# Gated causal cross-attention and int8-rounded LoRA feed-forward, both with residuals

A Trainium2 kernel in raw Bass, and a series of changes to it. Each change is traced through the code, then its result is given.

The kernel runs two phases over 32 batches with every engine in its own instruction list. The attention phase has 64 steps, each taking eight heads of one batch; beside the loads on SP, four slot lists (layer-norm roots and probability scaling on Pool, exponentials and high parts on ACT, masking, low parts and residuals on DVE, all matmuls and transposes on PE) are skewed by three steps around a loop of seven trips of eight steps. The feed-forward phase has eight groups of four batches, also software-pipelined around a short loop whose first and last calls are written out on ACT, DVE and PE. SBUF buffers alternate by the parity of the step, batch, pair or group, and eight one-bank PSUM tensors are reused throughout. Only semaphores order the engines against each other, with awaited counts computed from the loop register and the position in the loop body.

## The inputs

The reference program's inputs, by name, type and shape:

~~~text
x: float32 [32, 128, 128]
ctx_1024: float32 [32, 128, 128]
mask_BxS2_bf0: bool [32, 128]
g_xattn: float32 [1]
g_ffn: float32 [1]
L0_xattn_Wq: float32 [128, 1024]
L0_xattn_Wk: float32 [128, 1024]
L0_xattn_Wv: float32 [128, 1024]
L0_xattn_Wo: float32 [1024, 128]
L0_xattn_bo: float32 [128]
L0_ffn_W_fc: float32 [512, 128]
L0_ffn_b_fc: float32 [512]
L0_ffn_A_fc: float32 [16, 128]
L0_ffn_B_fc: float32 [512, 16]
L0_ffn_W_proj: float32 [128, 512]
L0_ffn_b_proj: float32 [128]
L0_ffn_A_proj: float32 [16, 512]
L0_ffn_B_proj: float32 [128, 16]
~~~

## The kernel

This version passes the check below.

~~~python
from contextlib import ExitStack
import concourse.bass as bass
import concourse.mybir as mybir
import numpy as np
F32 = mybir.dt.float32
F32R = mybir.dt.float32r
ALU = mybir.AluOpType
ACT = mybir.ActivationFunctionType
AX = mybir.AxisListType
RMAX = bass.bass_isa.ReduceOp.max
P = 128
BATCHES, HEADS, DH = 32, 16, 64
INNER = HEADS * DH
FF, RANK = 512, 16
CHUNKS = FF // P
SCALE = DH ** -0.5
EPS = 1e-5
FMAX = float(np.finfo(np.float32).max)
QMAX = 127.0
LORA_SCALE = 2.0
ROUND = 12582912.0
PAIRS = BATCHES // 2
STEP_HEADS = 8
STEPS = BATCHES * HEADS // STEP_HEADS
BODY = 8
LEAD = 3
JOBS = 14
JOB = ([("turn", 0), ("turn", 1)] + [("u", n) for n in range(4)] + [("v", 0), ("v", 1)]
       + [("u", n) for n in range(4, 8)] + [("v", 2), ("v", 3)])
SLOT_JOBS = [[0, 1, 2, 3], [4, 5, 6], [7, 8, 9], [10, 11, 12, 13]]
SPLITS = [n for n, (kind, _) in enumerate(JOB) if kind != "v"]
NSPLIT = len(SPLITS)
GROUPS = BATCHES // 4
def splits_before(n):
    return sum(m < n for m in SPLITS)
def exists(i, c, end=STEPS, per=BODY):
    return not isinstance(i, int) or 0 <= per * i + c < end
def reused(i, c):
    return not isinstance(i, int) or 2 * i + c >= 2
def build(nc, x, ctx, mask, g_xattn, g_ffn, Wq, Wk, Wv, Wo, bo, W_fc, b_fc, A_fc, B_fc, W_proj,
          b_proj, A_proj, B_proj, out):
    st = ExitStack()
    with st:
        def sb(name, shape, dt=F32):
            return st.enter_context(nc.sbuf_tensor(name, shape, dt))
        def sem(name):
            return st.enter_context(nc.semaphore(name))
        X = sb("X", [P, BATCHES * P])
        C = sb("C", [P, 2, 2 * P])
        maskb = sb("maskb", [P, BATCHES * P], mybir.dt.uint8)
        ident = sb("ident", [P, P])
        causal = sb("causal", [P, P])
        bias = sb("bias", [P, 2, P])
        xn = sb("xn", [P, 2, 2 * P])
        tT_hi = sb("tT_hi", [P, 2, 4 * P], F32R)
        tT_lo = sb("tT_lo", [P, 2, 4 * P], F32R)
        u_hi = sb("u_hi", [P, 2, HEADS, 2 * P], F32R)
        u_lo = sb("u_lo", [P, 2, HEADS, 2 * P], F32R)
        v = sb("v", [P, 2, 2, INNER])
        masked = sb("masked", [P, 2, STEP_HEADS, P])
        prob = sb("prob", [P, 2, STEP_HEADS, P])
        probT = sb("probT", [P, 2, STEP_HEADS, P])
        headT = sb("headT", [P, 2, 4 * P])
        rowmax = sb("rowmax", [P, 2, STEP_HEADS])
        negmax = sb("negmax", [P, 2, STEP_HEADS])
        rowsum = sb("rowsum", [P, 2, STEP_HEADS])
        invsum = sb("invsum", [P, 2, STEP_HEADS])
        stats = sb("stats", [P, 4, 6])
        meanvar = sb("meanvar", [P, 4, 2])
        rstd = sb("rstd", [P, 4])
        power = sb("power", [P, 4])
        M_hi = sb("M_hi", [P, HEADS, P], F32R)
        M_lo = sb("M_lo", [P, HEADS, P], F32R)
        Wv_raw = sb("Wv_raw", [P, INNER])
        Wv_hi = sb("Wv_hi", [P, INNER], F32R)
        Wv_lo = sb("Wv_lo", [P, INNER], F32R)
        Wo_sb = sb("Wo_sb", [P, INNER // P, P])
        gates = sb("gates", [P, 2])
        gbias = sb("gbias", [P, 2, P])
        Wf = sb("Wf", [P, 2, FF])
        Wt = sb("Wt", [P, 2, FF])
        W1_hi = sb("W1_hi", [P, FF], F32R)
        W1_lo = sb("W1_lo", [P, FF], F32R)
        W2T = sb("W2T", [P, CHUNKS, P])
        bfc = sb("bfc", [P, CHUNKS])
        Afc = sb("Afc", [RANK, P])
        Apr = sb("Apr", [RANK, FF])
        Bfc = sb("Bfc", [P, CHUNKS, RANK])
        Bpr = sb("Bpr", [P, RANK])
        BT = sb("BT", [RANK, FF + P])
        wabs = sb("wabs", [P, 6])
        wall = sb("wall", [P, 2])
        wscale = sb("wscale", [P, 4])
        Wq_sb, Wk_sb = (probT[:, n].rearrange("p h j -> p (h j)") for n in range(2))
        WqT, WkT = (prob[:, n] for n in range(2))
        hid = v[:, :].rearrange("p a b (f t) -> p a (b f) t", f=2)
        xn2 = masked[:, :].rearrange("p a (b c) j -> p a b (c j)", b=2)[:, :, 0]
        yout = masked[:, :].rearrange("p a (b c) j -> p a b (c j)", b=2)[:, :, 1]
        x2T_hi = u_hi[:, 0, 0:4].rearrange("p (a b) t -> p a (b t)", a=2)
        x2T_lo = u_lo[:, 0, 0:4].rearrange("p (a b) t -> p a (b t)", a=2)
        S0, S1, T0, T1, J0, J1, OB, YB = (
            st.enter_context(nc.psum_tensor(n, [P, 512], F32))
            for n in ("S0", "S1", "T0", "T1", "J0", "J1", "OB", "YB"))
        score_bank, turn_bank, job_bank = (S0, S1), (T0, T1), (J0, J1)
        (ld_wq, ld_wk, ld_x0, ld_c0, ld_x1, ld_c1, ld_mask, ld_wv, ld_wo, ld_bias, ld_gate, ld_ffn,
         ld_lora) = (sem(n) for n in (
             "ld_wq", "ld_wk", "ld_x0", "ld_c0", "ld_x1", "ld_c1", "ld_mask", "ld_wv", "ld_wo",
             "ld_bias", "ld_gate", "ld_ffn", "ld_lora"))
        (ident_set, consts_set, w_turned, wqT_ready, wkT_ready, m_ready, m_hi_ready, m_lo_ready,
         wv_hi_ready, wv_lo_ready, gates_ready, wo_ready, gbias_ready, bT_turned, bT_ready,
         lora_ready, wprep, wmax_ready, wm_turned, w1_hi_ready, w12_ready) = (sem(n) for n in (
             "ident_set", "consts_set", "w_turned", "wqT_ready", "wkT_ready", "m_ready",
             "m_hi_ready", "m_lo_ready", "wv_hi_ready", "wv_lo_ready", "gates_ready", "wo_ready",
             "gbias_ready", "bT_turned", "bT_ready", "lora_ready", "wprep", "wmax_ready",
             "wm_turned", "w1_hi_ready", "w12_ready"))
        (scores_done, masked_done, negmax_done, exp_done, inv_done, prob_done, turned_done,
         probT0_done, probT1_done, heads_done, headT_done, y_done, x_done, bias_done, job_done,
         job_hi_done, job_lo_done, ln_stats, ln_rstd, ln_done, resid_done) = (sem(n) for n in (
             "scores_done", "masked_done", "negmax_done", "exp_done", "inv_done", "prob_done",
             "turned_done", "probT0_done", "probT1_done", "heads_done", "headT_done", "y_done",
             "x_done", "bias_done", "job_done", "job_hi_done", "job_lo_done", "ln_stats", "ln_rstd",
             "ln_done", "resid_done"))
        (f_stats, f_rstd, f_norm, f_turned, f_hi, f_lo, f_up, f_gelu, f_down, f_out, f_resid,
         stored0, stored1) = (sem(n) for n in (
             "f_stats", "f_rstd", "f_norm", "f_turned", "f_hi", "f_lo", "f_up", "f_gelu", "f_down",
             "f_out", "f_resid", "stored0", "stored1"))
        stored = (stored0, stored1)
        passed = sem("passed")
        block = st.enter_context(nc.Block())
        x_v = x.rearrange("b p d -> p b d")
        c_v = ctx.rearrange("b p d -> p b d")
        out_v = out.rearrange("b p d -> p b d")
        X_b = X[:, :].rearrange("p (b d) -> p b d", d=P)
        FIRST = 4
        @block.sync
        def _(sp):
            sp.dma_start(Wk_sb, Wk).then_inc(ld_wk, 16)
            def load_ctx(i, c):
                if c >= 2:
                    sp.wait_ge(job_done, JOBS * (2 * i + c - 2) + 2)
                sp.dma_start(C[:, c % 2, :].rearrange("p (b d) -> p b d", d=P),
                             c_v[:, bass.ds(4 * i + 2 * c, 2), :]).then_inc((ld_c0, ld_c1)[c % 2], 16)
            load_ctx(0, 0)
            sp.dma_start(maskb[:, :], mask.rearrange("(a b) j -> a (b j)", a=1)
                         .to_broadcast([P, BATCHES * P])).then_inc(ld_mask, 16)
            sp.dma_start(Wo_sb[:, :, :], Wo.rearrange("(q p) d -> p q d", p=P)).then_inc(ld_wo, 16)
            sp.dma_start(Wf[:, 0, :].rearrange("p (c d) -> p c d", d=P),
                         W_fc.rearrange("(c p) d -> p c d", p=P)).then_inc(ld_ffn, 16)
            sp.dma_start(Wf[:, 1, :], W_proj).then_inc(ld_ffn, 16)
            load_ctx(0, 1)
            sp.dma_start(X_b[:, FIRST:BATCHES], x_v[:, FIRST:BATCHES]).then_inc(ld_x1, 16)
            with sp.Fori(0, PAIRS // 2 - 1) as i:
                load_ctx(i, 2)
                load_ctx(i, 3)
            def store(i, c):
                sp.wait_ge(f_out, 2 * i + c + 1)
                sp.dma_start(out_v[:, bass.ds(8 * i + 4 * c, 4), :],
                             yout[:, c % 2].rearrange("p (b d) -> p b d", d=P))\
                    .then_inc(stored[c % 2], 16)
            with sp.Fori(0, GROUPS // 2) as i:
                store(i, 0)
                store(i, 1)
            sp.wait_ge(stored0, 16 * GROUPS // 2)
            sp.wait_ge(stored1, 16 * GROUPS // 2)
        @block.gpsimd
        def _(pool):
            pool.memset(ident[:, :], 0.0).then_inc(ident_set, 1)
            pool.memset(causal[:, :], 0.0).then_inc(consts_set, 1)
            pool.memset(power[:, :], -0.5).then_inc(consts_set, 1)
            pool.wait_ge(ident_set, 1)
            pool.affine_select(out=ident[:, :], in_=ident[:, :], compare_op=ALU.not_equal, fill=1.0,
                               base=0, pattern=[[-1, P]], channel_multiplier=1).then_inc(ident_set, 1)
            pool.wait_ge(consts_set, 1)
            pool.affine_select(out=causal[:, :], in_=causal[:, :], compare_op=ALU.is_ge, fill=-FMAX,
                               base=0, pattern=[[-1, P]], channel_multiplier=1).then_inc(consts_set, 1)
            pool.dma_start(gates[:, 0:1], g_xattn.rearrange("(a b) -> a b", a=1)
                           .to_broadcast([P, 1])).then_inc(ld_gate, 16)
            pool.dma_start(gates[:, 1:2], g_ffn.rearrange("(a b) -> a b", a=1)
                           .to_broadcast([P, 1])).then_inc(ld_gate, 16)
            pool.dma_start(gbias[:, 0, :], bo.rearrange("(a b) -> a b", a=1)
                           .to_broadcast([P, P])).then_inc(ld_bias, 16)
            pool.dma_start(gbias[:, 1, :], b_proj.rearrange("(a b) -> a b", a=1)
                           .to_broadcast([P, P])).then_inc(ld_bias, 16)
            pool.dma_start(Afc[:, :], A_fc).then_inc(ld_lora, 16)
            pool.dma_start(Apr[:, :], A_proj).then_inc(ld_lora, 16)
            pool.dma_start(Bfc[:, :, :], B_fc.rearrange("(c p) r -> p c r", p=P)).then_inc(ld_lora, 16)
            pool.dma_start(Bpr[:, :], B_proj).then_inc(ld_lora, 16)
            with nc.allow_non_contiguous_dma(reason="512 biases, once"):
                pool.dma_start(bfc[:, :], b_fc.rearrange("(c p) -> p c", p=P)).then_inc(ld_lora, 16)
            def pair_rstd(i, c):
                pool.wait_ge(ln_stats, 5 * (2 * i + c) + 5)
                mv = meanvar[:, 2 * (c % 2):2 * (c % 2) + 2, 1]
                pool.tensor_tensor(rstd[:, 2 * (c % 2):2 * (c % 2) + 2], mv, power[:, 0:2], ALU.pow)\
                    .then_inc(ln_rstd, 1)
            def pair_resid(i, c):
                pool.wait_ge(ln_done, 2 * i + c + 1)
                xp = X_b[:, bass.ds(4 * i + 2 * c, 2), :]
                pool.tensor_tensor(xp, xp, gbias[:, 0:1, :].to_broadcast([P, 2, P]), ALU.add)\
                    .then_inc(resid_done, 1)
            def normalise(i, c):
                for g in range(2):
                    pool.wait_ge(inv_done, 16 * i + 2 * c + g + 1)
                    pr = prob[:, c % 2, 4 * g:4 * g + 4, :]
                    pool.tensor_tensor(pr, pr, invsum[:, c % 2, 4 * g:4 * g + 4].unsqueeze(2)
                                       .to_broadcast([P, 4, P]), ALU.mult).then_inc(prob_done, 1)
            def slot(i, c):
                if c % 4 == 3 and exists(i, c // 4 + 2, PAIRS, 2):
                    pair_rstd(i, c // 4 + 2)
                if exists(i, c):
                    normalise(i, c)
                if c % 4 == 3 and exists(i, c // 4 + 2, PAIRS, 2):
                    pair_resid(i, c // 4 + 2)
            pool.wait_ge(consts_set, 3)
            pair_rstd(0, 0)
            pair_rstd(0, 1)
            pool.wait_ge(wprep, 6)
            pool.partition_all_reduce(wall[:, :], wabs[:, 4:6], P, RMAX).then_inc(wmax_ready, 1)
            pool.wait_ge(gbias_ready, 2)
            pair_resid(0, 0)
            pair_resid(0, 1)
            for c in range(LEAD):
                slot(0, c)
            with pool.Fori(0, STEPS // BODY - 1) as i:
                for c in range(LEAD, LEAD + BODY):
                    slot(i, c)
            for c in range(LEAD, BODY):
                slot(STEPS // BODY - 1, c)
            def group_rstd(i, c):
                pool.wait_ge(f_stats, 5 * (2 * i + c) + 5)
                pool.tensor_tensor(rstd[:, :], meanvar[:, :, 1], power[:, :], ALU.pow)\
                    .then_inc(f_rstd, 1)
            def group_resid(i, c):
                pool.wait_ge(f_norm, 2 * i + c + 1)
                xg = X_b[:, bass.ds(8 * i + 4 * c, 4), :]
                pool.tensor_tensor(xg, xg, gbias[:, 1:2, :].to_broadcast([P, 4, P]), ALU.add)\
                    .then_inc(f_resid, 1)
            with pool.Fori(0, GROUPS // 2) as i:
                for c in range(2):
                    group_rstd(i, c)
                    group_resid(i, c)
        @block.scalar
        def _(act):
            act.dma_start(Wq_sb, Wq).then_inc(ld_wq, 16)
            act.dma_start(X_b[:, 0:FIRST], x_v[:, 0:FIRST]).then_inc(ld_x0, 16)
            act.dma_start(Wv_raw[:, :], Wv).then_inc(ld_wv, 16)
            act.wait_ge(ld_gate, 32)
            act.activation(gates[:, :], gates[:, :], ACT.Tanh).then_inc(gates_ready, 1)
            for n in range(2):
                act.wait_ge(w_turned, n + 1)
                act.activation(WqT[:, 4 * n:4 * n + 4, :],
                               score_bank[n][:, :].rearrange("p (c d) -> p c d", d=P), ACT.Copy)\
                    .then_inc(wqT_ready, 1)
            act.wait_ge(ld_wv, 16)
            act.activation(Wv_hi[:, :], Wv_raw[:, :], ACT.Copy).then_inc(wv_hi_ready, 1)
            for n, bank in enumerate((J0, J1, OB, YB)):
                act.wait_ge(m_ready, n + 1)
                h0 = n % 2 + STEP_HEADS * (n // 2)
                act.activation(M_hi[:, h0:h0 + 7:2, :], bank[:, :].rearrange("p (h d) -> p h d", d=P),
                               ACT.Copy).then_inc(m_hi_ready, 1)
            def job_hi(i, c, n):
                kind, which = JOB[n]
                act.wait_ge(job_done, JOBS * (2 * i + c) + n + 1)
                par, bank = c % 2, job_bank[n % 2]
                if kind == "turn":
                    dst, src = tT_hi[:, par, 2 * P * which:2 * P * which + 2 * P], bank[:, 0:2 * P]
                elif kind == "u":
                    dst = u_hi[:, par, 2 * which:2 * which + 2, :]
                    src = bank[:, :].rearrange("p (h t) -> p h t", h=2)
                else:
                    dst = v[:, par, which // 2, 512 * (which % 2):512 * (which % 2) + 512]
                    src = bank[:, :]
                act.activation(dst, src, ACT.Copy).then_inc(job_hi_done, 1)
            def exps(i, c, g):
                act.wait_ge(negmax_done, 16 * i + 2 * c + g + 1)
                if c >= 2:
                    act.wait_ge(turned_done, 16 * i + 2 * (c - 2) + g + 1)
                for h in range(4 * g, 4 * g + 4):
                    e = act.activation(prob[:, c % 2, h, :], masked[:, c % 2, h, :], ACT.Exp,
                                       bias=negmax[:, c % 2, h:h + 1], scale=SCALE,
                                       accum_out=rowsum[:, c % 2, h:h + 1])
                e.then_inc(exp_done, 1)
            def probT_copy(i, c):
                act.wait_ge(turned_done, 16 * i + 2 * c + 1)
                if c >= 2:
                    act.wait_ge(heads_done, 8 * i + c - 1)
                act.activation(probT[:, c % 2, 0:4, :], T0[:, :].rearrange("p (h j) -> p h j", h=4),
                               ACT.Copy).then_inc(probT0_done, 1)
            def slot(i, c):
                jobs = SLOT_JOBS[c % 4] if exists(i, c // 4 + 1, PAIRS, 2) else []
                pn = c // 4 + 1
                if exists(i, c):
                    exps(i, c, 0)
                for n in jobs[0:1]:
                    job_hi(i, pn, n)
                if exists(i, c):
                    exps(i, c, 1)
                for n in jobs[1:2]:
                    job_hi(i, pn, n)
                if exists(i, c - 1):
                    probT_copy(i, c - 1)
                for n in jobs[2:]:
                    job_hi(i, pn, n)
            for n in range(JOBS):
                job_hi(0, 0, n)
            act.wait_ge(wm_turned, 1)
            act.activation(W1_hi[:, :], S0[:, :], ACT.Copy).then_inc(w1_hi_ready, 1)
            for c in range(LEAD):
                slot(0, c)
            with act.Fori(0, STEPS // BODY - 1) as i:
                for c in range(LEAD, LEAD + BODY):
                    slot(i, c)
            for c in range(LEAD, LEAD + BODY):
                slot(STEPS // BODY - 1, c)
            def turned_hi(i, c):
                act.wait_ge(f_turned, 2 * i + c + 1)
                act.activation(x2T_hi[:, c % 2], S0[:, :], ACT.Copy).then_inc(f_hi, 1)
            def gelu(i, c, f):
                act.wait_ge(f_up, 4 * (2 * i + c) + f + 1)
                if c >= 2:
                    act.wait_ge(f_down, 2 * i + c - 1)
                act.activation(hid[:, c % 2, f], turn_bank[f % 2][:, :], ACT.Gelu,
                               bias=bfc[:, f:f + 1]).then_inc(f_gelu, 1)
            def group(i, c):
                for f in range(CHUNKS):
                    if exists(i, c, GROUPS, 2):
                        gelu(i, c, f)
                if exists(i, c + 1, GROUPS, 2):
                    turned_hi(i, c + 1)
            act.wait_ge(ld_lora, 80)
            turned_hi(0, 0)
            group(0, 0)
            group(0, 1)
            with act.Fori(0, GROUPS // 2 - 2) as i:
                group(i, 2)
                group(i, 3)
            for c in (2, 3):
                group(GROUPS // 2 - 2, c)
        @block.vector
        def _(dve):
            def pair_stats(i, c):
                k = 5 * (2 * i + c)
                for r in range(2):
                    dve.bn_stats(stats[:, 2 * (c % 2) + r, :],
                                 X[:, bass.ds((4 * i + 2 * c + r) * P, P)]).then_inc(ln_stats, 1)
                dve.wait_ge(ln_stats, k + 2)
                dve.sem_inc(passed, 1)
                for r in range(2):
                    s = 2 * (c % 2) + r
                    dve.bn_aggr(meanvar[:, s, :], stats[:, s, :]).then_inc(ln_stats, 1)
                dve.wait_ge(ln_stats, k + 4)
                mv = meanvar[:, 2 * (c % 2):2 * (c % 2) + 2, 1]
                dve.tensor_scalar(mv, mv, EPS, None, ALU.add).then_inc(ln_stats, 1)
            def pair_norm(i, c):
                dve.wait_ge(ln_rstd, 2 * i + c + 1)
                for r in range(2):
                    s = 2 * (c % 2) + r
                    n = dve.tensor_scalar(xn[:, c % 2, P * r:P * r + P],
                                          X[:, bass.ds((4 * i + 2 * c + r) * P, P)],
                                          meanvar[:, s, 0:1], rstd[:, s:s + 1],
                                          ALU.subtract, ALU.mult)
                n.then_inc(ln_done, 1)
            def job_lo(i, c, n):
                kind, which = JOB[n]
                if kind == "v":
                    return
                dve.wait_ge(job_hi_done, JOBS * (2 * i + c) + n + 1)
                par, bank = c % 2, job_bank[n % 2]
                if kind == "turn":
                    cut = slice(2 * P * which, 2 * P * which + 2 * P)
                    dst, hi, src = tT_lo[:, par, cut], tT_hi[:, par, cut], bank[:, 0:2 * P]
                else:
                    cut = slice(2 * which, 2 * which + 2)
                    dst, hi = u_lo[:, par, cut, :], u_hi[:, par, cut, :]
                    src = bank[:, :].rearrange("p (h t) -> p h t", h=2)
                dve.tensor_tensor(dst, src, hi.bitcast(F32), ALU.subtract).then_inc(job_lo_done, 1)
            def batch_bias(i, c):
                dve.scalar_tensor_tensor(out=bias[:, c // 2 % 2, :],
                                         in0=maskb[:, bass.ds((4 * i + c // 2) * P, P)], scalar=-FMAX,
                                         in1=causal[:, :], op0=ALU.mult, op1=ALU.min)\
                    .then_inc(bias_done, 1)
            def mask_max(i, c, g):
                if g == 0:
                    dve.wait_ge(bias_done, 4 * i + c // 2 + 1)
                dve.wait_ge(scores_done, 16 * i + 2 * c + g + 1)
                if c >= 2:
                    dve.wait_ge(exp_done, 16 * i + 2 * (c - 2) + g + 1)
                dve.sem_inc(passed, 1)
                for n in range(4):
                    h = 4 * g + n
                    m = dve.tensor_tensor_reduce(masked[:, c % 2, h, :],
                                                 score_bank[g][:, n * P:n * P + P],
                                                 bias[:, c // 2 % 2, :], 1.0, -FMAX, ALU.add, ALU.max,
                                                 rowmax[:, c % 2, h:h + 1])
                m.then_inc(masked_done, 1)
                dve.wait_ge(masked_done, 16 * i + 2 * c + g + 1)
                cut = slice(4 * g, 4 * g + 4)
                dve.tensor_scalar(negmax[:, c % 2, cut], rowmax[:, c % 2, cut], -SCALE, None, ALU.mult)\
                    .then_inc(negmax_done, 1)
            def inverse(i, c, g):
                dve.wait_ge(exp_done, 16 * i + 2 * c + g + 1)
                cut = slice(4 * g, 4 * g + 4)
                dve.reciprocal(invsum[:, c % 2, cut], rowsum[:, c % 2, cut]).then_inc(inv_done, 1)
            def probT_copy(i, c):
                dve.wait_ge(turned_done, 16 * i + 2 * c + 2)
                if c >= 2:
                    dve.wait_ge(heads_done, 8 * i + c - 1)
                dve.tensor_copy(probT[:, c % 2, 4:8, :], T1[:, :].rearrange("p (h j) -> p h j", h=4))\
                    .then_inc(probT1_done, 1)
            def headT_copy(i, c):
                dve.wait_ge(heads_done, 8 * i + c + 1)
                dve.tensor_copy(headT[:, c % 2, :], OB[:, :]).then_inc(headT_done, 1)
            def add_y(i, c):
                dve.wait_ge(y_done, 8 * i + c + 1)
                dve.wait_ge(resid_done, 2 * i + c // 4 + 1)
                xb = X[:, bass.ds((4 * i + c // 2) * P, P)]
                dve.tensor_tensor(xb, YB[:, 0:P], xb, ALU.add).then_inc(x_done, 1)
            def slot(i, c):
                jobs = SLOT_JOBS[c % 4] if exists(i, c // 4 + 1, PAIRS, 2) else []
                pn = c // 4 + 1
                ln = c % 4 == 3 and exists(i, c // 4 + 2, PAIRS, 2)
                if exists(i, c) and c % 2 == 0:
                    batch_bias(i, c)
                if exists(i, c - 2):
                    headT_copy(i, c - 2)
                if exists(i, c):
                    mask_max(i, c, 0)
                if ln:
                    pair_stats(i, c // 4 + 2)
                for n in jobs[0:1]:
                    job_lo(i, pn, n)
                if exists(i, c):
                    mask_max(i, c, 1)
                if exists(i, c - 3) and c % 2 == 0:
                    add_y(i, c - 3)
                for n in jobs[1:2]:
                    job_lo(i, pn, n)
                if exists(i, c):
                    inverse(i, c, 0)
                if exists(i, c - 1):
                    probT_copy(i, c - 1)
                if exists(i, c):
                    inverse(i, c, 1)
                if ln:
                    pair_norm(i, c // 4 + 2)
                for n in jobs[2:]:
                    job_lo(i, pn, n)
            dve.wait_ge(ld_x0, 16)
            pair_stats(0, 0)
            for n in range(2):
                dve.wait_ge(w_turned, n + 3)
                dve.tensor_copy(WkT[:, 4 * n:4 * n + 4, :],
                                turn_bank[n][:, :].rearrange("p (c d) -> p c d", d=P))\
                    .then_inc(wkT_ready, 1)
            pair_norm(0, 0)
            pair_stats(0, 1)
            for n, bank in enumerate((J0, J1, OB, YB)):
                dve.wait_ge(m_hi_ready, n + 1)
                cut = slice(n % 2 + STEP_HEADS * (n // 2), n % 2 + STEP_HEADS * (n // 2) + 7, 2)
                dve.tensor_tensor(M_lo[:, cut, :], bank[:, :].rearrange("p (h d) -> p h d", d=P),
                                  M_hi[:, cut, :].bitcast(F32), ALU.subtract).then_inc(m_lo_ready, 1)
            dve.wait_ge(wv_hi_ready, 1)
            dve.tensor_tensor(Wv_lo[:, :], Wv_raw[:, :], Wv_hi[:, :].bitcast(F32), ALU.subtract)\
                .then_inc(wv_lo_ready, 1)
            pair_norm(0, 1)
            dve.wait_ge(gates_ready, 1)
            dve.wait_ge(ld_bias, 32)
            for n in range(2):
                dve.tensor_scalar(gbias[:, n, :], gbias[:, n, :], gates[:, n:n + 1], None, ALU.mult)\
                    .then_inc(gbias_ready, 1)
            dve.wait_ge(ld_wo, 16)
            dve.tensor_scalar(Wo_sb[:, :, :], Wo_sb[:, :, :], gates[:, 0:1], None, ALU.mult)\
                .then_inc(wo_ready, 1)
            dve.wait_ge(ld_ffn, 32)
            for n in range(2):
                dve.tensor_reduce(wabs[:, n:n + 1], Wf[:, n, :], AX.X, ALU.max).then_inc(wprep, 1)
                dve.tensor_reduce(wabs[:, 2 + n:3 + n], Wf[:, n, :], AX.X, ALU.min).then_inc(wprep, 1)
            dve.wait_ge(wprep, 4)
            for n in range(2):
                dve.scalar_tensor_tensor(out=wabs[:, 4 + n:5 + n], in0=wabs[:, 2 + n:3 + n], scalar=-1.0,
                                         in1=wabs[:, n:n + 1], op0=ALU.mult, op1=ALU.max)\
                    .then_inc(wprep, 1)
            for n in range(JOBS):
                job_lo(0, 0, n)
            dve.wait_ge(bT_turned, 1)
            dve.tensor_copy(BT[:, 0:FF], S0[0:RANK, :]).then_inc(bT_ready, 1)
            dve.tensor_copy(BT[:, FF:FF + P], S1[0:RANK, 0:P]).then_inc(bT_ready, 1)
            dve.wait_ge(wmax_ready, 1)
            dve.tensor_scalar(wscale[:, 0:2], wall[:, :], 1.0 / QMAX, None, ALU.mult).then_inc(wprep, 1)
            dve.wait_ge(wprep, 7)
            dve.reciprocal(wscale[:, 2:4], wscale[:, 0:2]).then_inc(wprep, 1)
            for n in range(2):
                dve.wait_ge(wprep, 8 + 3 * n)
                dve.tensor_scalar(Wt[:, n, :], Wf[:, n, :], wscale[:, 2 + n:3 + n], ROUND,
                                  ALU.mult, ALU.add).then_inc(wprep, 1)
                dve.wait_ge(wprep, 9 + 3 * n)
                dve.tensor_scalar(Wt[:, n, :], Wt[:, n, :], ROUND, QMAX, ALU.subtract, ALU.min)\
                    .then_inc(wprep, 1)
                dve.wait_ge(wprep, 10 + 3 * n)
                dve.tensor_scalar(Wt[:, n, :], Wt[:, n, :], -QMAX - 1, wscale[:, n:n + 1],
                                  ALU.max, ALU.mult).then_inc(wprep, 1)
            dve.wait_ge(lora_ready, 1)
            dve.wait_ge(wprep, 14)
            for n in range(2):
                dve.scalar_tensor_tensor(out=Wt[:, n, :], in0=turn_bank[n][:, :], scalar=LORA_SCALE,
                                         in1=Wt[:, n, :], op0=ALU.mult, op1=ALU.add).then_inc(wprep, 1)
            dve.wait_ge(w1_hi_ready, 1)
            dve.tensor_tensor(W1_lo[:, :], S0[:, :], W1_hi[:, :].bitcast(F32), ALU.subtract)\
                .then_inc(w12_ready, 1)
            dve.tensor_scalar(W2T[:, :, :], S1[:, :].rearrange("p (c d) -> p c d", d=P), gates[:, 1:2],
                              None, ALU.mult).then_inc(w12_ready, 1)
            dve.wait_ge(ld_mask, 16)
            dve.wait_ge(consts_set, 3)
            for c in range(LEAD):
                slot(0, c)
            dve.wait_ge(ld_x1, 16)
            with dve.Fori(0, STEPS // BODY - 1) as i:
                for c in range(LEAD, LEAD + BODY):
                    slot(i, c)
            for c in range(LEAD, LEAD + BODY):
                slot(STEPS // BODY - 1, c)
            def group_stats(i, c):
                k = 5 * (2 * i + c)
                for b in range(4):
                    s = dve.bn_stats(stats[:, b, :], X[:, bass.ds((8 * i + 4 * c + b) * P, P)])
                    s.then_inc(f_stats, 1) if b in (1, 3) else None
                dve.wait_ge(f_stats, k + 2)
                dve.sem_inc(passed, 1)
                for b in range(4):
                    s = dve.bn_aggr(meanvar[:, b, :], stats[:, b, :])
                    s.then_inc(f_stats, 1) if b in (1, 3) else None
                dve.wait_ge(f_stats, k + 4)
                dve.tensor_scalar(meanvar[:, :, 1], meanvar[:, :, 1], EPS, None, ALU.add)\
                    .then_inc(f_stats, 1)
            def group_norm(i, c):
                dve.wait_ge(f_rstd, 2 * i + c + 1)
                if c >= 2:
                    dve.wait_ge(f_turned, 2 * i + c - 1)
                for b in range(4):
                    n = dve.tensor_scalar(xn2[:, c % 2, b * P:b * P + P],
                                          X[:, bass.ds((8 * i + 4 * c + b) * P, P)],
                                          meanvar[:, b, 0:1], rstd[:, b:b + 1],
                                          ALU.subtract, ALU.mult)
                n.then_inc(f_norm, 1)
            def turned_lo(i, c):
                dve.wait_ge(f_hi, 2 * i + c + 1)
                dve.tensor_tensor(x2T_lo[:, c % 2], S0[:, :], x2T_hi[:, c % 2].bitcast(F32),
                                  ALU.subtract).then_inc(f_lo, 1)
            def group_out(i, c):
                dve.wait_ge(f_down, 2 * i + c + 1)
                dve.wait_ge(f_resid, 2 * i + c + 1)
                if reused(i, c):
                    dve.wait_ge(stored[c % 2], 16 * (i + c // 2))
                dve.tensor_tensor(yout[:, c % 2], job_bank[c % 2][:, :],
                                  X[:, bass.ds((8 * i + 4 * c) * P, 4 * P)], ALU.add)\
                    .then_inc(f_out, 1)
            def group(i, c):
                if exists(i, c - 1, GROUPS, 2):
                    group_out(i, c - 1)
                if exists(i, c + 1, GROUPS, 2):
                    turned_lo(i, c + 1)
                if exists(i, c + 2, GROUPS, 2):
                    group_stats(i, c + 2)
                    group_norm(i, c + 2)
            dve.wait_ge(x_done, BATCHES)
            group_stats(0, 0)
            group_norm(0, 0)
            group_stats(0, 1)
            group_norm(0, 1)
            turned_lo(0, 0)
            group(0, 0)
            group(0, 1)
            with dve.Fori(0, GROUPS // 2 - 2) as i:
                group(i, 2)
                group(i, 3)
            for c in (2, 3, 4):
                group(GROUPS // 2 - 2, c)
        @block.tensor
        def _(pe):
            def split3(dst, w_hi, w_lo, m_hi, m_lo):
                pe.matmul(dst, w_hi, m_hi, start=True, stop=False)
                pe.matmul(dst, w_hi, m_lo, start=False, stop=False)
                return pe.matmul(dst, w_lo, m_hi, start=False, stop=True)
            pe.wait_ge(ident_set, 2)
            for w, loaded, banks in ((Wq_sb, ld_wq, score_bank), (Wk_sb, ld_wk, turn_bank)):
                pe.wait_ge(loaded, 16)
                for n in range(2):
                    for c in range(4):
                        t = pe.transpose(banks[n][:, c * P:c * P + P],
                                         w[:, (4 * n + c) * P:(4 * n + c + 1) * P], ident[:, :])
                    t.then_inc(w_turned, 1)
            pe.wait_ge(wqT_ready, 2)
            pe.wait_ge(wkT_ready, 2)
            for n, bank in enumerate((J0, J1, OB, YB)):
                rows = slice(DH * (n % 2), DH * (n % 2) + DH)
                for k in range(4):
                    ch = 4 * (n // 2) + k
                    m = pe.matmul(bank[:, k * P:k * P + P], WkT[rows, ch, :], WqT[rows, ch, :],
                                  start=True, stop=True)
                m.then_inc(m_ready, 1)
            def job(i, c, n):
                kind, which = JOB[n]
                par, bank = c % 2, job_bank[n % 2]
                pair = 2 * i + c
                if n >= 2 or c >= 1:
                    last = JOBS * pair + n - 2
                    pe.wait_ge(job_hi_done, last + 1)
                    if n >= 2 and JOB[n - 2][0] != "v":
                        pe.wait_ge(job_lo_done, NSPLIT * pair + splits_before(n - 1))
                if kind == "turn":
                    if which == 0:
                        pe.wait_ge(ln_done, pair + 1)
                    else:
                        pe.wait_ge((ld_c0, ld_c1)[par], 16 * (i + c // 2 + 1))
                    for r in range(2):
                        m = pe.transpose(bank[:, r * P:r * P + P],
                                         (xn, C)[which][:, par, r * P:r * P + P], ident[:, :])
                elif kind == "u":
                    pe.wait_ge(job_lo_done, NSPLIT * pair + 2)
                    for r in range(2):
                        h = 2 * which + r
                        m = split3(bank[:, 256 * r:256 * r + 256], M_hi[:, h, :], M_lo[:, h, :],
                                   tT_hi[:, par, 2 * P:4 * P], tT_lo[:, par, 2 * P:4 * P])
                else:
                    cols = slice(512 * (which % 2), 512 * (which % 2) + 512)
                    keys = slice((2 + which // 2) * P, (3 + which // 2) * P)
                    m = split3(bank[:, :], tT_hi[:, par, keys], tT_lo[:, par, keys],
                               Wv_hi[:, cols], Wv_lo[:, cols])
                m.then_inc(job_done, 1)
            def scores(i, c):
                r, half = c // 2 % 2, c % 2
                par = c // 4 % 2
                pair = 2 * i + c // 4
                pe.wait_ge(job_lo_done, NSPLIT * pair + (10 if half else 6))
                for g in range(2):
                    if c >= 1:
                        pe.wait_ge(masked_done, 16 * i + 2 * (c - 1) + g + 1)
                    hs = slice(8 * half + 4 * g, 8 * half + 4 * g + 4)
                    split3(score_bank[g][:, :].rearrange("p (h j) -> p h j", h=4),
                           tT_hi[:, par, r * P:r * P + P], tT_lo[:, par, r * P:r * P + P],
                           u_hi[:, par, hs, r * P:r * P + P], u_lo[:, par, hs, r * P:r * P + P])\
                        .then_inc(scores_done, 1)
            def turn(i, c):
                for g in range(2):
                    pe.wait_ge(prob_done, 16 * i + 2 * c + g + 1)
                    if c >= 1:
                        pe.wait_ge((probT0_done, probT1_done)[g], 8 * i + c)
                    for n in range(4):
                        t = pe.transpose(turn_bank[g][:, n * P:n * P + P],
                                         prob[:, c % 2, 4 * g + n, :], ident[:, :])
                    t.then_inc(turned_done, 1)
            def attend(i, c):
                par, r, half = c // 4 % 2, c // 2 % 2, c % 2
                pe.wait_ge(job_hi_done, JOBS * (2 * i + c // 4) + (14 if r else 8))
                if c >= 1:
                    pe.wait_ge(headT_done, 8 * i + c)
                pe.wait_ge(probT0_done, 8 * i + c + 1)
                for h in range(STEP_HEADS):
                    if h == 4:
                        pe.wait_ge(probT1_done, 8 * i + c + 1)
                    rows = slice(DH * (h % 2), DH * (h % 2) + DH)
                    col = (8 * half + h) * DH
                    m = pe.matmul(OB[rows, h // 2 * P:h // 2 * P + P], v[:, par, r, col:col + DH],
                                  probT[:, c % 2, h, :], start=True, stop=True)
                m.then_inc(heads_done, 1)
            def project(i, c):
                half = c % 2
                if half == 0 and c >= 2:
                    pe.wait_ge(x_done, 4 * i + c // 2)
                pe.wait_ge(headT_done, 8 * i + c + 1)
                for q in range(4):
                    m = pe.matmul(YB[:, 0:P], headT[:, c % 2, q * P:q * P + P],
                                  Wo_sb[:, 4 * half + q, :], start=(half == 0 and q == 0),
                                  stop=(half == 1 and q == 3))
                m.then_inc(y_done, 1)
            def slot(i, c):
                jobs = SLOT_JOBS[c % 4] if exists(i, c // 4 + 1, PAIRS, 2) else []
                pn = c // 4 + 1
                if exists(i, c):
                    scores(i, c)
                for n in jobs[0:2]:
                    job(i, pn, n)
                if exists(i, c - 1):
                    turn(i, c - 1)
                for n in jobs[2:3]:
                    job(i, pn, n)
                if exists(i, c - 1):
                    attend(i, c - 1)
                for n in jobs[3:]:
                    job(i, pn, n)
                if exists(i, c - 2):
                    project(i, c - 2)
            pe.wait_ge(m_lo_ready, 4)
            pe.wait_ge(wv_lo_ready, 1)
            for n in range(JOBS):
                job(0, 0, n)
            pe.wait_ge(ld_lora, 80)
            for c in range(CHUNKS):
                pe.transpose(S0[0:RANK, c * P:c * P + P], Bfc[:, c, :], ident[:, :])
            pe.transpose(S1[0:RANK, 0:P], Bpr[:, :], ident[:, :]).then_inc(bT_turned, 1)
            pe.wait_ge(bT_ready, 2)
            for c in range(CHUNKS):
                pe.matmul(T0[:, c * P:c * P + P], BT[:, c * P:c * P + P], Afc[:, :],
                          start=True, stop=True)
            pe.matmul(T1[:, :], BT[:, FF:FF + P], Apr[:, :], start=True, stop=True)\
                .then_inc(lora_ready, 1)
            pe.wait_ge(wprep, 16)
            for n in range(2):
                for c in range(CHUNKS):
                    t = pe.transpose(score_bank[n][:, c * P:c * P + P], Wt[:, n, c * P:c * P + P],
                                     ident[:, :])
            t.then_inc(wm_turned, 1)
            pe.wait_ge(w12_ready, 2)
            pe.wait_ge(wo_ready, 1)
            for c in range(LEAD):
                slot(0, c)
            with pe.Fori(0, STEPS // BODY - 1) as i:
                for c in range(LEAD, LEAD + BODY):
                    slot(i, c)
            for c in range(LEAD, LEAD + BODY):
                slot(STEPS // BODY - 1, c)
            def turn_x(i, c):
                pe.wait_ge(f_norm, 2 * i + c + 1)
                if c >= 1:
                    pe.wait_ge(f_lo, 2 * i + c)
                for b in range(4):
                    t = pe.transpose(S0[:, b * P:b * P + P], xn2[:, c % 2, b * P:b * P + P],
                                     ident[:, :])
                t.then_inc(f_turned, 1)
            def up(i, c, f):
                pe.wait_ge(f_lo, 2 * i + c + 1)
                if c >= 1 or f >= 2:
                    pe.wait_ge(f_gelu, 4 * (2 * i + c) + f - 1)
                split3(turn_bank[f % 2][:, :], W1_hi[:, f * P:f * P + P], W1_lo[:, f * P:f * P + P],
                       x2T_hi[:, c % 2], x2T_lo[:, c % 2]).then_inc(f_up, 1)
            def down(i, c, t):
                pe.wait_ge(f_gelu, 4 * (2 * i + c) + 4)
                if reused(i, c):
                    pe.wait_ge(f_out, 2 * i + c - 1)
                for f in range(CHUNKS):
                    m = pe.matmul(job_bank[c % 2][:, t * P:t * P + P],
                                  hid[:, c % 2, f, t * P:t * P + P], W2T[:, f, :],
                                  start=(f == 0), stop=(f == CHUNKS - 1))
                if t == 3:
                    m.then_inc(f_down, 1)
            def group(i, c):
                for f in range(CHUNKS):
                    if exists(i, c, GROUPS, 2):
                        up(i, c, f)
                    if exists(i, c - 1, GROUPS, 2):
                        down(i, c - 1, f)
                if exists(i, c + 1, GROUPS, 2):
                    turn_x(i, c + 1)
            turn_x(0, 0)
            group(0, 0)
            group(0, 1)
            with pe.Fori(0, GROUPS // 2 - 2) as i:
                group(i, 2)
                group(i, 3)
            for c in (2, 3, 4):
                group(GROUPS // 2 - 2, c)
_INS = ["x", "ctx_1024", "mask_BxS2_bf0", "g_xattn", "g_ffn", "L0_xattn_Wq", "L0_xattn_Wk",
        "L0_xattn_Wv", "L0_xattn_Wo", "L0_xattn_bo", "L0_ffn_W_fc", "L0_ffn_b_fc", "L0_ffn_A_fc",
        "L0_ffn_B_fc", "L0_ffn_W_proj", "L0_ffn_b_proj", "L0_ffn_A_proj", "L0_ffn_B_proj"]
def kernel(**inputs):
    import concourse.bacc as bacc
    from concourse.bass_utils import run_bass_kernel_spmd
    nc = bacc.Bacc("TRN2", target_bir_lowering=False, num_devices=1)
    arrays, args = {}, []
    for name in _INS:
        a = np.ascontiguousarray(inputs[name])
        arrays[f"in_{name}"] = a
        args.append(nc.dram_tensor(f"in_{name}", a.shape, mybir.dt.from_np(a.dtype),
                                   kind="ExternalInput").ap())
    args.append(nc.dram_tensor("out", (BATCHES, P, P), F32, kind="ExternalOutput").ap())
    build(nc, *args)
    r = run_bass_kernel_spmd(nc, [arrays], core_ids=[0])
    return r.results[0]["out"]
~~~

## The check

Each version is built for the chip and then run in the instruction-level simulator with its race detector on. The run must end, and the outputs must be finite and agree with the reference within bounds. A version can fail by a data race (a PSUM bank conflict among them), a semaphore race, a deadlock, NaN or inf, wrong values, a read of memory that it has not written, or a refusal by the build. The simulator fills memory that was never written with NaN and refuses most reads of bytes that still belong to an earlier tile.

## Change 1, to the kernel above

~~~diff
--- before.py
+++ after.py
@@ -330,11 +330,9 @@
             turned_hi(0, 0)
             group(0, 0)
             group(0, 1)
-            with act.Fori(0, GROUPS // 2 - 2) as i:
+            with act.Fori(0, GROUPS // 2 - 1) as i:
                 group(i, 2)
                 group(i, 3)
-            for c in (2, 3):
-                group(GROUPS // 2 - 2, c)
         @block.vector
         def _(dve):
             def pair_stats(i, c):
@@ -408,6 +406,8 @@
                     .then_inc(probT1_done, 1)
             def headT_copy(i, c):
                 dve.wait_ge(heads_done, 8 * i + c + 1)
+                if c >= 2:
+                    dve.wait_ge(y_done, 8 * i + c - 1)
                 dve.tensor_copy(headT[:, c % 2, :], OB[:, :]).then_inc(headT_done, 1)
             def add_y(i, c):
                 dve.wait_ge(y_done, 8 * i + c + 1)
~~~

The scalar engine's feed-forward loop takes over its two peeled last calls of `group` by running one more trip, and `headT_copy` gains a wait on `y_done`. Two things are to be checked: whether every `f_turned` count that `turned_hi` awaits in the last trip is reached by `turn_x`, and whether the `y_done` count awaited in `headT_copy` is always reached by a `project` not itself behind that copy.

PE raises `f_turned` once per `turn_x`. Its calls are `turn_x(0, 0)`, groups 1 and 2 from the two `group` calls ahead of its loop, 3 to 6 from two loop trips, and 7 from `group(2, 2)`; after that `exists(2, 4, GROUPS, 2)` tests 8 < 8 and adds none. The total is 8. ACT's loop now runs `i` = 0, 1, 2 with `i` a register, and `exists` is true for anything that is not an int. In the last trip `group(i, 3)` does the four `gelu` calls of group 7 and then `turned_hi(i, 4)`, which waits for 2·2 + 4 + 1 = 9.

Where `c >= 2`, `headT_copy` of step s awaits `y_done` s − 1, the `project` of step s − 2. DVE makes that copy in slot s + 2. PE issues that `project` in slot s, needing `headT_done` s − 1 and at most the `add_y` of step s − 3, both from DVE slot s. This wait is met.

With group 7's `gelu` calls done, the other engines can finish their lists, and nothing is left that raises `f_turned`. ACT stands at 8 against 9 and the run cannot end.

Verdict: it deadlocks.

Result: the version deadlocked.

~~~text
DeadlockException: Deadlock detected!
simulate(): machine quiescent with 6 timeline(s) still parked — deadlock:
  The program has branches, so an instruction said to be still to come may never run.
  Core 0: ACT is stuck at I-947 (Activation, kernel.py:316): f_turned (Sem158) is 8 and must be >= 9. Everything found on this core that adds to it has run; PE I-3625 (Matmult, kernel.py:726) is the last in program order.
  Core 0: SP is stuck at I-3706 (EventSemaphore): barrier_Pool_Activation_PE_DVE_SP_release (Sem97) is 0 and must be >= 1. PL I-3709 (EventSemaphore) would add 4, but comes 1 instruction after I-3708, where PL is stuck.
  Core 0: PL is stuck at I-3708 (EventSemaphore): barrier_Pool_Activation_PE_DVE_SP_gather (Sem96) is 3 and must be >= 4. ACT I-3699 (Drain) would add 1, but comes 4 instructions after I-947, where ACT is stuck.
[cut]
~~~

## Change 2, to the kernel above

~~~diff
--- before.py
+++ after.py
@@ -330,11 +330,9 @@
             turned_hi(0, 0)
             group(0, 0)
             group(0, 1)
-            with act.Fori(0, GROUPS // 2 - 2) as i:
+            with act.Fori(0, GROUPS // 2 - 1) as i:
                 group(i, 2)
                 group(i, 3)
-            for c in (2, 3):
-                group(GROUPS // 2 - 2, c)
         @block.vector
         def _(dve):
             def pair_stats(i, c):
@@ -408,6 +406,8 @@
                     .then_inc(probT1_done, 1)
             def headT_copy(i, c):
                 dve.wait_ge(heads_done, 8 * i + c + 1)
+                if c >= 2:
+                    dve.wait_ge(y_done, 8 * i + c - 1)
                 dve.tensor_copy(headT[:, c % 2, :], OB[:, :]).then_inc(headT_done, 1)
             def add_y(i, c):
                 dve.wait_ge(y_done, 8 * i + c + 1)
@@ -734,7 +734,7 @@
                        x2T_hi[:, c % 2], x2T_lo[:, c % 2]).then_inc(f_up, 1)
             def down(i, c, t):
                 pe.wait_ge(f_gelu, 4 * (2 * i + c) + 4)
-                if reused(i, c):
+                if c >= 2:
                     pe.wait_ge(f_out, 2 * i + c - 1)
                 for f in range(CHUNKS):
                     m = pe.matmul(job_bank[c % 2][:, t * P:t * P + P],
~~~

The scalar engine's feed-forward loop absorbs its peeled last calls, `headT_copy` gains a `y_done` wait, and `down` chooses its `f_out` wait by `c >= 2`. Two things are to be checked: whether each `down` in the loop overwrites `job_bank` only after `group_out` has read its earlier contents, and whether every `f_turned` count awaited by `turned_hi` in the last trip is produced by `turn_x`.

PE's `group(i, 2)` calls `down(i, 1)`, where `c` is 1 and no `f_out` wait is emitted; `group(i, 3)` calls `down(i, 2)`, which waits for 2i + 1. For group g = 2i + 1 the bank is J1, last read by `group_out` of group g − 2. `down` still waits for `f_gelu` 4g + 4, each `gelu` for its `f_up`, and each `up` for `f_lo` g + 1. DVE's `group` issues `group_out(i, c - 1)` ahead of `turned_lo(i, c + 1)`, so the reader of J1 stands before the `turned_lo` of group g in VectorE's strict FIFO queue. The overwrite stays ordered.

`turn_x` runs once for each of groups 0 to 7, because PE's last `group` calls have an int `i` and `exists(2, 4, GROUPS, 2)` is false. So `f_turned` ends at 8. ACT's loop now takes `i` to 2 as a register, for which `exists` always holds. `group(i, 3)` therefore follows group 7's `gelu` calls with `turned_hi(i, 4)`, waiting for 9.

PE has no `turn_x` left, so ACT never leaves that wait and the run deadlocks.

Verdict: it deadlocks.

Result: the version deadlocked.

~~~text
DeadlockException: Deadlock detected!
simulate(): machine quiescent with 6 timeline(s) still parked — deadlock:
  The program has branches, so an instruction said to be still to come may never run.
  Core 0: ACT is stuck at I-947 (Activation, kernel.py:316): f_turned (Sem158) is 8 and must be >= 9. Everything found on this core that adds to it has run; PE I-3617 (Matmult, kernel.py:726) is the last in program order.
  Core 0: PE is stuck at I-3694 (EventSemaphore, just after kernel.py:740): barrier_Pool_Activation_PE_DVE_SP_release (Sem97) is 0 and must be >= 1. PL I-3701 (EventSemaphore) would add 4, but comes 1 instruction after I-3700, where PL is stuck.
[cut]
~~~

## Change 3, to the kernel above

~~~diff
--- before.py
+++ after.py
@@ -411,7 +411,8 @@
                 dve.tensor_copy(headT[:, c % 2, :], OB[:, :]).then_inc(headT_done, 1)
             def add_y(i, c):
                 dve.wait_ge(y_done, 8 * i + c + 1)
-                dve.wait_ge(resid_done, 2 * i + c // 4 + 1)
+                if c < 4:
+                    dve.wait_ge(resid_done, 2)
                 xb = X[:, bass.ds((4 * i + c // 2) * P, P)]
                 dve.tensor_tensor(xb, YB[:, 0:P], xb, ALU.add).then_inc(x_done, 1)
             def slot(i, c):
@@ -524,7 +525,6 @@
                     s = dve.bn_stats(stats[:, b, :], X[:, bass.ds((8 * i + 4 * c + b) * P, P)])
                     s.then_inc(f_stats, 1) if b in (1, 3) else None
                 dve.wait_ge(f_stats, k + 2)
-                dve.sem_inc(passed, 1)
                 for b in range(4):
                     s = dve.bn_aggr(meanvar[:, b, :], stats[:, b, :])
                     s.then_inc(f_stats, 1) if b in (1, 3) else None
~~~

`add_y` now waits on `resid_done` only for `c < 4`, at a fixed count of 2, and `group_stats` loses its increment of `passed`. Two things are to be checked: whether `pair_resid` for every later pair is ordered before `add_y` touches the same part of `X`, and whether all four `bn_aggr` calls in `group_stats` read `stats` only after `bn_stats` has written it.

Pool runs `pair_resid` for pairs 0 and 1 ahead of its first slot, and for pair p ≥ 2 in slot 4p − 5. `normalise` for pair p's steps, 4p to 4p + 3, comes later in the same list. `add_y` of step s waits for `y_done` s + 1, which needs `project`, `headT_copy`, `attend` and `turn` of step s, and `turn` waits for `prob_done` 2s + 2 from `normalise`. The Trainium skill (GPSIMD Engine Reference) has each core start an instruction after its share of the previous one, and an instruction complete only when all eight cores are done. That `prob_done` therefore covers the earlier `pair_resid`. The fixed count 2 is supplied by pairs 0 and 1.

In `group_stats` the `bn_stats` calls raise `f_stats` at `b` 1 and 3, and each group adds 2 + 2 + 1 = 5, matching `k`. Count k + 2 means the fourth `bn_stats` is complete; the other three stand ahead of it in VectorE's FIFO queue. The wait now sits directly before the first `bn_aggr`, with three more queued behind it. No line waits on `passed`, so both places hold.

Verdict: it passes the check.

Result: the version passed the check.

## Change 4, on top of change 3

~~~diff
--- before.py
+++ after.py
@@ -35,8 +35,6 @@
     return sum(m < n for m in SPLITS)
 def exists(i, c, end=STEPS, per=BODY):
     return not isinstance(i, int) or 0 <= per * i + c < end
-def reused(i, c):
-    return not isinstance(i, int) or 2 * i + c >= 2
 def build(nc, x, ctx, mask, g_xattn, g_ffn, Wq, Wk, Wv, Wo, bo, W_fc, b_fc, A_fc, B_fc, W_proj,
           b_proj, A_proj, B_proj, out):
     st = ExitStack()
@@ -210,13 +208,12 @@
                     normalise(i, c)
                 if c % 4 == 3 and exists(i, c // 4 + 2, PAIRS, 2):
                     pair_resid(i, c // 4 + 2)
-            pool.wait_ge(consts_set, 3)
             pair_rstd(0, 0)
-            pair_rstd(0, 1)
             pool.wait_ge(wprep, 6)
             pool.partition_all_reduce(wall[:, :], wabs[:, 4:6], P, RMAX).then_inc(wmax_ready, 1)
             pool.wait_ge(gbias_ready, 2)
             pair_resid(0, 0)
+            pair_rstd(0, 1)
             pair_resid(0, 1)
             for c in range(LEAD):
                 slot(0, c)
@@ -330,11 +327,9 @@
             turned_hi(0, 0)
             group(0, 0)
             group(0, 1)
-            with act.Fori(0, GROUPS // 2 - 2) as i:
+            with act.Fori(0, GROUPS // 2 - 1) as i:
                 group(i, 2)
                 group(i, 3)
-            for c in (2, 3):
-                group(GROUPS // 2 - 2, c)
         @block.vector
         def _(dve):
             def pair_stats(i, c):
@@ -408,6 +403,8 @@
                     .then_inc(probT1_done, 1)
             def headT_copy(i, c):
                 dve.wait_ge(heads_done, 8 * i + c + 1)
+                if c >= 2:
+                    dve.wait_ge(y_done, 8 * i + c - 1)
                 dve.tensor_copy(headT[:, c % 2, :], OB[:, :]).then_inc(headT_done, 1)
             def add_y(i, c):
                 dve.wait_ge(y_done, 8 * i + c + 1)
@@ -525,6 +522,7 @@
                     s = dve.bn_stats(stats[:, b, :], X[:, bass.ds((8 * i + 4 * c + b) * P, P)])
                     s.then_inc(f_stats, 1) if b in (1, 3) else None
                 dve.wait_ge(f_stats, k + 2)
+                dve.sem_inc(passed, 1)
                 for b in range(4):
                     s = dve.bn_aggr(meanvar[:, b, :], stats[:, b, :])
                     s.then_inc(f_stats, 1) if b in (1, 3) else None
@@ -548,7 +546,7 @@
             def group_out(i, c):
                 dve.wait_ge(f_down, 2 * i + c + 1)
                 dve.wait_ge(f_resid, 2 * i + c + 1)
-                if reused(i, c):
+                if c >= 2:
                     dve.wait_ge(stored[c % 2], 16 * (i + c // 2))
                 dve.tensor_tensor(yout[:, c % 2], job_bank[c % 2][:, :],
                                   X[:, bass.ds((8 * i + 4 * c) * P, 4 * P)], ALU.add)\
@@ -734,7 +732,7 @@
                        x2T_hi[:, c % 2], x2T_lo[:, c % 2]).then_inc(f_up, 1)
             def down(i, c, t):
                 pe.wait_ge(f_gelu, 4 * (2 * i + c) + 4)
-                if reused(i, c):
+                if c >= 2:
                     pe.wait_ge(f_out, 2 * i + c - 1)
                 for f in range(CHUNKS):
                     m = pe.matmul(job_bank[c % 2][:, t * P:t * P + P],
~~~

Pool setup drops a `consts_set` wait and moves `pair_rstd(0, 1)` later, the scalar loop absorbs its peeled calls, and several waits on `y_done`, `stored` and `f_out` change. Two things are to be checked: whether `group_out` rewrites `yout` only after the earlier store from it has finished, and whether `wprep` and `gbias_ready` can reach their awaited counts before `pair_rstd(0, 1)` raises `ln_rstd`.

In DVE's loop `group_out(i, 1)` has `c` = 1 and emits no `stored` wait, so in trip 1 group 3 rewrites `yout[:, 1]` unordered against group 1's store.

Pool waits for `wprep` 6 and `gbias_ready` 2 ahead of `pair_rstd(0, 1)`. DVE raises both only after `pair_norm(0, 1)`, which waits for `ln_rstd` 2, and `pair_rstd(0, 1)` is the second increment: a circle. ACT's extra trip also awaits `f_turned` 9 where PE gives 8.

All these come after `pair_rstd(0, 0)`. `consts_set` is raised by the `causal` memset, the `power` memset and the `causal` select, in that order. The remaining Pool wait is for 1, covering the `causal` memset alone. `pair_rstd(0, 0)` waits for `ln_stats` 5, DVE's first work, and then reads `power[:, 0:2]`; no awaited count covers the memset of `power`. The Trainium skill (GPSIMD Engine Reference) reports stale reads of partitions a different core wrote; here each core reads its own sixteen, so it is the check's rule that breaks. That read is a data race.

Verdict: it fails with a data race.

Result: the version failed with a data race.

~~~text
RaceCondition: Single-core race (core 0)
READ(power) without proper synchronization with prior op WRITE(power) which is Pool instruction #7, but this READ is only synchronized with Pool instructions through #6.
Prior Instruction I-132 :  PL Memset out=[dt.float32@power_set:[[4, 128], [1, 4]]] mode=Const constant=3204448256  update:S[consts_set]++1
Current Instruction I-151 :  PL TensorTensor wait:S[ln_stats]>=5 out=[dt.float32@rstd_set:[[4, 128], [1, 2]]] in=[dt.float32@meanvar_set+1:[[8, 128], [2, 2]], dt.float32@power_set:[[4, 128], [1, 2]]] op=AluOpType.pow  update:S[ln_rstd]++1
~~~

## Change 5, to the kernel above

~~~diff
--- before.py
+++ after.py
@@ -342,10 +342,9 @@
                 for r in range(2):
                     dve.bn_stats(stats[:, 2 * (c % 2) + r, :],
                                  X[:, bass.ds((4 * i + 2 * c + r) * P, P)]).then_inc(ln_stats, 1)
-                dve.wait_ge(ln_stats, k + 2)
-                dve.sem_inc(passed, 1)
                 for r in range(2):
                     s = 2 * (c % 2) + r
+                    dve.wait_ge(ln_stats, k + r + 1)
                     dve.bn_aggr(meanvar[:, s, :], stats[:, s, :]).then_inc(ln_stats, 1)
                 dve.wait_ge(ln_stats, k + 4)
                 mv = meanvar[:, 2 * (c % 2):2 * (c % 2) + 2, 1]
@@ -384,7 +383,6 @@
                 dve.wait_ge(scores_done, 16 * i + 2 * c + g + 1)
                 if c >= 2:
                     dve.wait_ge(exp_done, 16 * i + 2 * (c - 2) + g + 1)
-                dve.sem_inc(passed, 1)
                 for n in range(4):
                     h = 4 * g + n
                     m = dve.tensor_tensor_reduce(masked[:, c % 2, h, :],
~~~

In `pair_stats` one shared wait becomes a wait before each `bn_aggr`, and the increments of `passed` leave `pair_stats` and `mask_max`. Two things are to be checked: whether each `bn_aggr` starts only after the `bn_stats` filling its slot of `stats` has finished, and whether all four `tensor_tensor_reduce` calls in `mask_max` stay ordered behind the write of `bias` and the earlier reads of `masked`.

`ln_stats` gains five per pair, all from DVE: two `bn_stats`, two `bn_aggr` and one `tensor_scalar`, so `k` = 5·(2i + c) is the count at a pair's start. Both `bn_stats` are issued before either `bn_aggr`. The Trainium skill (PSUM) calls the VectorE queue strict FIFO, so k + 1 comes from `bn_stats` of `r` 0 and k + 2 from `r` 1; a `bn_aggr` cannot supply k + 2, as both `bn_stats` stand ahead of it. `bn_aggr` 0 waits for k + 1 and `bn_aggr` 1 for k + 2, each the writer of its own slot `s`.

`mask_max` waits for `bias_done` 4i + c // 2 + 1 when `g` is 0, then `scores_done`, then for `c >= 2` `exp_done` 16i + 2(c − 2) + g + 1, raised by the last of the four exponentials that read the same half of `masked` two steps earlier. These waits now stand directly before the first `tensor_tensor_reduce`; the other three queue behind it. The `g` 1 call follows the `g` 0 call, so `bias` is covered. `passed` has no waiter, and both places hold.

Verdict: it passes the check.

Result: the version passed the check.

## Change 6, to the kernel above

~~~diff
--- before.py
+++ after.py
@@ -298,6 +298,8 @@
                     job_hi(i, pn, n)
                 if exists(i, c - 1):
                     probT_copy(i, c - 1)
+                if exists(i, c):
+                    exps(i, c, 0)
                 for n in jobs[2:]:
                     job_hi(i, pn, n)
             for n in range(JOBS):
@@ -328,13 +330,12 @@
                     turned_hi(i, c + 1)
             act.wait_ge(ld_lora, 80)
             turned_hi(0, 0)
-            group(0, 0)
-            group(0, 1)
+            for c in range(3):
+                group(0, c)
             with act.Fori(0, GROUPS // 2 - 2) as i:
-                group(i, 2)
                 group(i, 3)
-            for c in (2, 3):
-                group(GROUPS // 2 - 2, c)
+                group(i, 4)
+            group(GROUPS // 2 - 2, 3)
         @block.vector
         def _(dve):
             def pair_stats(i, c):
~~~

The scalar engine's `slot` gains a second call of `exps(i, c, 0)` after `probT_copy`, and its feed-forward loop is rotated by one group. Two things are to be checked: whether the rotated loop handles each of the eight groups once with matching `f_turned`, `f_up` and `f_down` counts, and whether `exp_done` counts and `prob` contents still match what `inverse`, `mask_max` and `normalise` expect.

ACT now calls `group(0, 0)` to `group(0, 2)`, then `group(i, 3)` and `group(i, 4)` for `i` = 0, 1, which are groups 3 to 6, then `group(2, 3)`, group 7. The largest `f_turned` awaited is in `turned_hi(1, 5)`: 2 + 5 + 1 = 8, and PE supplies 8. `f_up` and `f_down` counts use 2i + c, and `c % 2` is the group's parity. The rotation holds.

In slot 0 ACT runs `exps(0, 0, 0)`, a job, `exps(0, 0, 1)`, a job, and `exps(0, 0, 0)` again. The repeat waits only for `negmax_done` 1, already met, and rewrites `rowsum[:, 0, 0:4]`. DVE's `inverse(0, 0, 0)` waits for `exp_done` 1, which the first call raised, and reads those columns. DVE's earlier `job_lo` wait reaches only the second job, ahead of the repeat. So the repeat's write and the `reciprocal`'s read are unordered, a data race on `rowsum`.

Two faults follow. `exp_done` rises by 3 per step, so `inverse(0, 1, 0)`'s count of 3 is met by step 0, and the repeat rewrites `prob` against `normalise`. Both come later: `normalise` needs this reciprocal's `inv_done`.

Verdict: it fails with a data race.

Result: the version failed with a data race.

~~~text
RaceCondition: Single-core race (core 0)
READ(rowsum) without proper synchronization with prior op WRITE(rowsum) which is Activation instruction #37, but this READ is only synchronized with Activation instructions through #36.
Prior Instruction I-420 : ACT Activation wait:S[negmax_done]>=1 out=[dt.float32@prob_set:[[2048, 128], [1, 128]], dt.float32@rowsum_set:[[16, 128], [1, 1]]] in=[dt.float32@masked_set:[[2048, 128], [1, 128]], dt.float32@negmax_set:[[16, 128], [1, 1]], 0.125, 0] func=ActivationFunctionType.Exp 
Current Instruction I-1194 : DVE Reciprocal wait:S[exp_done]>=1 out=[dt.float32@invsum_set:[[16, 128], [1, 4]]] in=[dt.float32@rowsum_set:[[16, 128], [1, 4]]]  update:S[inv_done]++1
~~~

## Change 7, to the kernel above

~~~diff
--- before.py
+++ after.py
@@ -630,7 +630,8 @@
                 r, half = c // 2 % 2, c % 2
                 par = c // 4 % 2
                 pair = 2 * i + c // 4
-                pe.wait_ge(job_lo_done, NSPLIT * pair + (10 if half else 6))
+                pe.wait_ge(job_lo_done,
+                           NSPLIT * pair + splits_before(JOB.index(("u", 4 * half + 3)) + 1))
                 for g in range(2):
                     if c >= 1:
                         pe.wait_ge(masked_done, 16 * i + 2 * (c - 1) + g + 1)
@@ -650,7 +651,7 @@
                     t.then_inc(turned_done, 1)
             def attend(i, c):
                 par, r, half = c // 4 % 2, c // 2 % 2, c % 2
-                pe.wait_ge(job_hi_done, JOBS * (2 * i + c // 4) + (14 if r else 8))
+                pe.wait_ge(job_hi_done, JOBS * (2 * i + c // 4) + JOB.index(("v", 2 * r + 1)) + 1)
                 if c >= 1:
                     pe.wait_ge(headT_done, 8 * i + c)
                 pe.wait_ge(probT0_done, 8 * i + c + 1)
~~~

The literal wait counts in `scores` and `attend` are replaced by expressions computed from positions in `JOB`. Two things are to be checked: whether the `job_lo_done` count in `scores` covers every `u_hi` and `u_lo` head that its half reads, and whether the `job_hi_done` count in `attend` covers both column halves of `v` for the batch selected by `r`.

`JOB` lists two turns at 0 and 1, `u` 0 to 3 at 2 to 5, `v` 0 and 1 at 6 and 7, `u` 4 to 7 at 8 to 11, and `v` 2 and 3 at 12 and 13. For `half` 0 the index of `("u", 3)` is 5, and `splits_before(6)` counts six non-`v` jobs. For `half` 1 the index of `("u", 7)` is 11, and `splits_before(12)` counts ten. Job `u` n fills heads 2n and 2n + 1, so six covers heads 0 to 7 and ten covers heads 8 to 15, exactly the `hs` slices of each half. `job_lo` itself waits for `job_hi_done` and reads `u_hi`, so its count covers `u_hi` as well as `u_lo`, and both turns with them.

`job_hi_done` counts all 14 jobs per pair. `v` job n writes batch n // 2, columns 512·(n % 2) onward. For `r` 0, `("v", 1)` sits at 7 and gives 8; for `r` 1, `("v", 3)` sits at 13 and gives 14. Each count includes the `v` job just before it, so both column halves are written when `attend` reads them.

Verdict: it passes the check.

Result: the version passed the check.

## Change 8, on top of change 5

~~~diff
--- before.py
+++ after.py
@@ -330,11 +330,9 @@
             turned_hi(0, 0)
             group(0, 0)
             group(0, 1)
-            with act.Fori(0, GROUPS // 2 - 2) as i:
+            with act.Fori(0, GROUPS // 2 - 1) as i:
                 group(i, 2)
                 group(i, 3)
-            for c in (2, 3):
-                group(GROUPS // 2 - 2, c)
         @block.vector
         def _(dve):
             def pair_stats(i, c):
@@ -383,6 +381,7 @@
                 dve.wait_ge(scores_done, 16 * i + 2 * c + g + 1)
                 if c >= 2:
                     dve.wait_ge(exp_done, 16 * i + 2 * (c - 2) + g + 1)
+                dve.sem_inc(passed, 1)
                 for n in range(4):
                     h = 4 * g + n
                     m = dve.tensor_tensor_reduce(masked[:, c % 2, h, :],
~~~

The scalar engine's feed-forward loop takes over its two peeled last calls of `group` by running one more trip, and `mask_max` increments `passed` again after its waits. Two things are to be checked: whether the `tensor_tensor_reduce` calls in `mask_max` remain ordered behind its waits, and whether every `f_turned` count that `turned_hi` awaits in the last trip is reached by `turn_x`.

In `mask_max` DVE waits for `bias_done` when `g` is 0, `scores_done` 16i + 2c + g + 1 and, for `c >= 2`, `exp_done` of the same half two steps earlier. Then come `dve.sem_inc(passed, 1)` and four `tensor_tensor_reduce` calls. No line waits on `passed`, and the increment lies between the waits and the reductions in the one DVE list, so all four reductions stay behind the waits.

`turn_x` raises `f_turned` once per group: group 0 ahead of PE's `group` calls, 1 and 2 before its loop, 3 to 6 in two trips, and 7 from `group(2, 2)`. PE's last calls use an int `i`, and `exists(2, 4, GROUPS, 2)` is false, so the sum is 8. ACT's loop now covers `i` = 0, 1, 2 with a register, for which `exists` cannot be false. In the third trip `group(i, 3)` issues group 7's four `gelu` calls and then `turned_hi(i, 4)`, whose wait is 2·2 + 4 + 1 = 9.

Those `gelu` calls let PE, DVE, Pool and SP run out their lists, and none of them raises `f_turned` again. ACT waits at 8 for a ninth increment, a deadlock.

Verdict: it deadlocks.

Result: the version deadlocked.

~~~text
DeadlockException: Deadlock detected!
simulate(): machine quiescent with 6 timeline(s) still parked — deadlock:
  The program has branches, so an instruction said to be still to come may never run.
  Core 0: ACT is stuck at I-947 (Activation, kernel.py:316): f_turned (Sem158) is 8 and must be >= 9. Everything found on this core that adds to it has run; PE I-3616 (Matmult, kernel.py:723) is the last in program order.
  Core 0: DVE is stuck at I-3695 (EventSemaphore, just after kernel.py:550): barrier_Pool_Activation_PE_DVE_SP_release (Sem97) is 0 and must be >= 1. PL I-3700 (EventSemaphore) would add 4, but comes 1 instruction after I-3699, where PL is stuck.
[cut]
~~~
